# A change to a kernel

A Trainium2 kernel in raw Bass. Each change is traced through the code before it is run; then its result is given, and at the end why.

## The inputs

From the reference program:

~~~python
kernel_name = 'mk_xattn_ffn_d1_seqx_r4_0881f4'
~~~

The reference program's inputs, by name, type and shape:

~~~text
x: float32 [4, 512, 512]
ctx_512: float32 [4, 512, 128]
L0_xattn_Wq: float32 [128, 128]
L0_xattn_Wk: float32 [128, 128]
L0_xattn_gamma_raw: float32 []
L0_ffn_router_weight: float32 [16, 512]
L0_ffn_router_bias: float32 [16]
L0_ffn_gate_up_proj: float32 [16, 512, 1024]
L0_ffn_gate_up_proj_bias: float32 [16, 1024]
L0_ffn_down_proj: float32 [16, 512, 512]
L0_ffn_down_proj_bias: float32 [16, 512]
~~~

## The kernel

This version passes the check below. Parts that the changes do not touch are left out, as marked.

~~~python
import concourse.bass as bass
from concourse import mybir
from contextlib import ExitStack
P = 128
NB, N, H = 4, 512, 512
C = 128
HEADS = 4
E, TOP_K, D = 16, 4, 512
RT = N // P
NT = NB * RT
TOKENS = NB * N
HC = H // P
KEEP = max(1, int(N * 0.3))
SIM_SCALE = 1.0 / ((C // HEADS) ** 0.5 * HEADS)
ALPHA, LIMIT = 1.702, 7.0
EPS = 1e-5
NEG = -3.0e38
GAINS = (0.8, 0.7, 0.6, 0.5, 0.4, 0.3)
QUANTILE, DENSITY = 0.54, 0.345
AIM = KEEP - 4.5
BIG = 2.0 ** 100
UNROLL = 4
TILES = -(-(TOKENS * TOP_K // P + E - 1) // UNROLL) * UNROLL
SLOTS = E * TOKENS
GU = 2 * D
WIDE = GU + H
TABLE = TILES + 4
LAPS = TILES // UNROLL
SURE = TOKENS * TOP_K // P // UNROLL - 1
FIELDS = {"expert": (0, 4, E - 1), "buffer": (0, 1, 1), "early_0": (4, 1, 1), "early_1": (5, 1, 1),
# ... lines 31 to 33 left out
HALF = HC // 2
RAW = (32 * HALF + 16, 32 * HALF)
def xattn_moe_kernel(nc, x, ctx_in, wq, wk, gamma_raw, rw, rb, gup, gupb, dwn, dwnb, out):
    f32r = mybir.dt.float32r
    fp32, u32, i32 = mybir.dt.float32, mybir.dt.uint32, mybir.dt.int32
    ALU = mybir.AluOpType
    ACT = mybir.ActivationFunctionType
    AX = mybir.AxisListType
    x_v = x.rearrange("b (r p) h -> p (b r) h", p=P)
    ctx_v = ctx_in.rearrange("b (r p) c -> p (b r) c", p=P)
    out_v = out.rearrange("b n h -> (b n) h")
    gup_v = gup.rearrange("e (c p) d -> e p c d", p=P)
    dwn_v = dwn.rearrange("e (c p) h -> e p c h", p=P)
    xn_d = nc.dram_tensor("xn_rows", [TOKENS + P, H], fp32, kind="Internal").ap()
    acc_d = nc.dram_tensor("acc_rows", [TOKENS + P, H], fp32, kind="Internal").ap()
    slot_d = nc.dram_tensor("slot_rows", [SLOTS + P, 2], u32, kind="Internal").ap()
    ctx = ExitStack()
    with ctx:
        def sb(name, shape, dt=fp32):
            return ctx.enter_context(nc.sbuf_tensor(name, shape, dt))
        def sem(name):
            return ctx.enter_context(nc.semaphore(name))
        banks = [ctx.enter_context(nc.psum_tensor(f"bank{i}", [P, 512], fp32)) for i in range(2)]
        bank67 = [ctx.enter_context(nc.psum_tensor(f"bank{i}", [P, 512], fp32)) for i in range(2, 4)]
        psG = [ctx.enter_context(nc.psum_tensor(f"gate_up_ps{i}", [P, GU], fp32)) for i in range(2)]
        ps_q, ps_k = banks
        ps_s = bank67
        ps_t = [psG[0][:, 0:512], psG[0][:, 512:1024]]
        ps_bd = [psG[1][:, 0:512], psG[0][:, 512:1024]]
        ps_m = psG[1][:, 512:1024]
        ps_logit = ps_m[:, 0:RT * E]
        ps_rank = ps_m[:, 64:64 + RT * E]
        ps_rw = ps_m[:, 128:128 + HC * E]
        ps_ok = ps_bd[0][:, 0:RT]
        ps_scT = ps_t[0][0:E, :]
        ps_x, ps_h = banks
        ps_y = bank67
        raw_w = sb("raw_w", [P, HC, WIDE])
        bgu = sb("bgu", [P, 3, GU])
        gslot = sb("gslot", [P, UNROLL, 2], u32)
        aslot = sb("aslot", [P, UNROLL, 2], u32)
        ident = sb("ident", [P, P])
        tile_tab = sb("tile_tab", [1, 2, TABLE], i32)
        laps_tab = sb("laps_tab", [1, 1], i32)
        slot_i = sb("slot_i", [P, NT * TOP_K], u32)
        payload = sb("payload", [P, NT * TOP_K, 2], u32)
        at = -(-nc.sbuf_base // 64) * 64
        half_bytes = 2 * HC * WIDE * 4
        w = nc.alloc_sbuf_tensor_at("w", [P, 2, 2, HC, WIDE], f32r, offset=at)
        even_half = sb("even_half", [P, half_bytes // 4 + 16])
        free = [at + 2 * half_bytes]
        def tile_sb(name, shape, dt=fp32):
            n = 4
            for d in shape[1:]:
                n *= d
            t = nc.alloc_sbuf_tensor_at(name, shape, dt, offset=free[0])
            free[0] += -(-n // 64) * 64
            return t
        xg = tile_sb("xg", [P, UNROLL, H])
        xh, xl = tile_sb("xh", [P, 2, H], f32r), tile_sb("xl", [P, 2, H], f32r)
        gu = tile_sb("gu", [P, GU])
        gc, uc = tile_sb("gc", [P, D]), tile_sb("uc", [P, D])
        sg, h1 = tile_sb("sg", [P, D]), tile_sb("h1", [P, D])
        hb = tile_sb("hb", [P, 2, D])
        hh, hl = tile_sb("hh", [P, 2, D], f32r), tile_sb("hl", [P, 2, D], f32r)
        yb = tile_sb("yb", [P, 2, H])
        x_sb = sb("x_sb", [P, NT, H])
        ctx_sb = sb("ctx_sb", [P, NT, C])
        wq_sb, wk_sb = sb("wq_sb", [P, C]), sb("wk_sb", [P, C])
        wqT, wkT = sb("wqT", [P, C]), sb("wkT", [P, C])
        rw_sb = sb("rw_sb", [E, H])
        rwT = sb("rwT", [P, HC * E])
        rb_sb = sb("rb_sb", [P, E])
        bd_sb = sb("bd_sb", [E, H])
        lower = sb("lower", [P, P])
        ones = sb("ones", [P, P])
        iota_e = sb("iota_e", [P, E])
        slot0_e = sb("slot0_e", [P, E])
        token_id = sb("token_id", [P, NT], i32)
        gam = sb("gam", [P, 4])
        eps_c = sb("eps_c", [P, 1])
        ctxT, qT, kT = sb("ctxT", [P, N]), sb("qT", [P, N]), sb("kT", [P, N])
        sim = sb("sim", [P, 2, RT, N])
        work = sb("work", [P, 2, N])
        junk = sb("junk", [P, RT, N], mybir.dt.bfloat16)
        minus_big = sb("minus_big", [P, 1])
        iota8 = sb("iota8", [P, 8])
        top8 = sb("top8", [P, RT, 8])
        pick = sb("pick", [P, RT, 8])
        above = sb("above", [P, RT])
        okv = sb("okv", [P, RT])
        okf = sb("okf", [P, 1])
        oki = sb("oki", [P, 1], i32)
        guess = sb("guess", [P, RT])
        nguess = sb("nguess", [P, 2, RT])
        slope = sb("slope", [P, 2, RT])
        signs = sb("signs", [P, 2, RT])
        step_u = sb("step_u", [P, 2, RT])
        st1 = sb("st1", [P, 2, RT, 6])
        mv1 = sb("mv1", [P, 2, RT, 2])
        sd1 = sb("sd1", [P, 2, RT])
        thr = sb("thr", [P, RT])
        A = sb("A", [P, RT, N])
        pads = (SLOTS + P) // P
        pad_i = A[:, 0, 0:pads].bitcast(i32)
        pad_rows = A[:].rearrange("p r n -> p (r n)")[:, N:N + 2 * pads].bitcast(i32).rearrange("p (a t) -> p a t", t=2)
        zero_rows = A[:, 3, :]
        x1 = sb("x1", [P, RT, N])
        xn2 = sb("xn2", [P, RT, N])
        xn2T = sb("xn2T", [P, RT, N])
        st = sb("st", [P, RT, 6])
        mv = sb("mv", [P, RT, 2])
        sd = sb("sd", [P, RT])
        rs = sb("rs", [P, RT])
        s1, b1 = sb("s1", [P, 2, RT]), sb("b1", [P, 2, RT])
        r2, b2 = sb("r2", [P, RT]), sb("b2", [P, RT])
        logit = sb("logit", [P, RT, E])
        best = sb("best", [P, RT, 8])
        best_i = sb("best_i", [P, RT, 8], u32)
        ek = sb("ek", [P, RT, TOP_K])
        dl = sb("dl", [P, RT, TOP_K])
        ex = sb("ex", [P, RT, TOP_K])
        ex_n = sb("ex_n", [P, RT, TOP_K])
        den = sb("den", [P, RT])
        score = sb("score", [P, RT, TOP_K])
        hot = sb("hot", [P, RT, TOP_K, E])
        hotv = sb("hotv", [P, RT, TOP_K, E])
        onehot = sb("onehot", [P, RT, E])
        before = sb("before", [P, NT + 1, E])
        dense = sb("dense", [P, RT, E])
        denseT = sb("denseT", [E, RT * P])
        pos = sb("pos", [P, RT, E])
        posk = sb("posk", [P, RT, TOP_K])
        base_out = xn2
        cnt = sb("cnt", [1, E])
        jtab = sb("jtab", [1, E])
        til = sb("til", [1, E])
        cum = sb("cum", [1, 2, E])
        ttab = sb("ttab", [1, TABLE])
        flat_a, flat_x = A[0:1].rearrange("p r n -> p (r n)"), xn2T[0:1].rearrange("p r n -> p (r n)")
        cmp_t = flat_a[:, 0:TABLE * E].rearrange("p (t e) -> p t e", e=E)
        tf = flat_a[:, TABLE * E:TABLE * (E + 8)].rearrange("p (w t) -> p w t", w=8)
        cmp_w = flat_x[:, 0:TABLE * E].rearrange("p (t e) -> p t e", e=E)
        word_f = flat_x[:, TABLE * (E + 1) + E * E:TABLE * (E + 3) + E * E].rearrange("p (w t) -> p w t", w=2)
        ncmp = flat_x[:, TABLE * E:TABLE * E + E * E].rearrange("p (t e) -> p t e", e=E)
        lapj = sb("lapj", [1, LAPS])
        S = {}
        for name in ("const_in", "ctx_in_s", "ctx_rest_in", "pad_out", "pool_c", "dve_c", "wT_ps", "wT_done", "gam_done",
                     "ctxT_ps", "ctxT_done", "q_ps", "k_ps", "qk_done", "s_ps", "s_done", "sig_done",
                     "a_done", "at_ps", "x1_done", "var1", "sd1", "aff1", "base_done", "var2", "sd2", "aff2",
                     "xn2_done", "xn2_out", "xt_ps", "xt_done", "logit_ps", "dl_done", "ex_done", "hot_done",
                     "rank_ps", "dense_done", "scT_ps", "scT_done", "bd_ps", "bo_done", "acc_out", "slots_done",
                     "payload_done", "scat", "chain", "cnt_ps", "table_done", "guess_done", "counted", "moved", "ok_done", "ok_ps",
                     "raw_in0", "raw_in1", "hi_done", "lo_done", "xT_ps", "xh_done", "xl_done", "gu_ps", "gu_read", "gc_done", "sg_done",
                     "h_done", "hT_ps", "hh_done", "hl_done", "y_ps", "y_done", "added",
                     "fin", "all_added", "achain", "pchain", "turn"):
            S[name] = sem(name)
        x_in = [sem(f"x_in{b}") for b in range(NB)]
        gslot_in = [sem(f"gslot_in{k}") for k in range(UNROLL)]
        aslot_in = [sem(f"aslot_in{k}") for k in range(UNROLL)]
        gathered = [sem(f"gathered{k}") for k in range(UNROLL)]
        def known(T, below=1):
            return isinstance(T, int) and T < below
        def word(eng, row, T):
            cell = tile_tab[0:1, row, T:T + 1] if isinstance(T, int) else tile_tab[0:1, row, bass.ds(T, 1)]
            return eng.value_load(cell, min_val=0, max_val=(1 << 24) - 1)
        def field(eng, value, name):
            at_bit, bits, most = FIELDS[name]
            return nc.s_assert_within(eng.snap((value >> at_bit) & ((1 << bits) - 1)), 0, most,
                                      skip_runtime_bounds_check_because="the table is built within these bounds")
        def final_lap(eng):
            return eng.value_load(laps_tab[0:1, 0:1], min_val=SURE, max_val=LAPS - 1)
        def slot_count(T, k):
            return 16 * ((T - k) // UNROLL + 1) if isinstance(T, int) else 4 * (T - k) + 16
        block = ctx.enter_context(nc.Block())
        @block.sync
        def _(sp):
            sp.dma_start(wq_sb[:], wq).then_inc(S["const_in"], 16)
            sp.dma_start(wk_sb[:], wk).then_inc(S["const_in"], 16)
            sp.dma_start(ctx_sb[:, 0:RT, :], ctx_v[:, 0:RT, :]).then_inc(S["ctx_in_s"], 16)
            sp.dma_start(rw_sb[:], rw).then_inc(S["const_in"], 16)
            sp.dma_start(bd_sb[:], dwnb).then_inc(S["const_in"], 16)
            sp.dma_start(rb_sb[:], rb.rearrange("(a e) -> a e", a=1).broadcast_to([P, E])).then_inc(S["const_in"], 16)
            sp.dma_start(gam[:, 0:1], gamma_raw.rearrange("(a e) -> a e", a=1).broadcast_to([P, 1])).then_inc(S["const_in"], 16)
            sp.dma_start(ctx_sb[:, RT:NT, :], ctx_v[:, RT:NT, :]).then_inc(S["ctx_rest_in"], 16)
            for b in range(NB):
                sp.dma_start(x_sb[:, b * RT:(b + 1) * RT, :], x_v[:, b * RT:(b + 1) * RT, :]).then_inc(x_in[b], 16)
            sp.wait_ge(S["dve_c"], 3)
            sp.dma_start(slot_d.rearrange("(p a) t -> p a t", p=P), pad_rows.bitcast(u32)).then_inc(S["pad_out"], 16)
            sp.dma_start(xn_d[TOKENS:TOKENS + P, :], zero_rows).then_inc(S["pad_out"], 16)
            sp.dma_start(acc_d[TOKENS:TOKENS + P, :], zero_rows).then_inc(S["pad_out"], 16)
            def load_half(e, h, bias_at, trio=0, j=0):
                gate_up, down, bias = (gup_v[e], dwn_v[e], gupb[e:e + 1, :]) if isinstance(e, int) else (
                    gup_v[bass.ds(e, 1)].rearrange("a p c d -> p (a c) d"),
                    dwn_v[bass.ds(e, 1)].rearrange("a p c d -> p (a c) d"), gupb[bass.ds(e, 1), :])
                done, at = S[f"raw_in{h}"], RAW[h] * (e if isinstance(e, int) else j)
                for c in range(HALF * h, HALF * (h + 1)):
                    if c % HALF:
                        if not isinstance(e, int):
                            sp.wait_ge(done, 3 * RAW[h] * trio + at)
                        elif e >= 2:
                            sp.wait_ge(done, at)
                    sp.dma_start(raw_w[:, c, 0:GU], gate_up[:, c, :]).then_inc(done, 16)
                    sp.dma_start(raw_w[:, c, GU:WIDE], down[:, c, :]).then_inc(done, 16)
                    at += 32
                    if c == 0:
                        sp.dma_start(bgu[:, bias_at, :], bias.broadcast_to([P, GU])).then_inc(done, 16)
                        at += 16
            load_half(0, 0, 0)
            load_half(0, 1, 0)
            for b in range(NB):
                rows = slice(b * N, (b + 1) * N)
                if b >= 2:
                    sp.wait_ge(S["lo_done"], HALF * (b - 1))
                    load_half(1, b - 2, 1)
                sp.wait_ge(S["xn2_done"], RT * (b + 1))
                sp.dma_start(xn_d[rows, :].rearrange("(r p) h -> p r h", p=P), xn2[:]).then_inc(S["xn2_out"], 16)
                sp.wait_ge(S["bo_done"], RT * (b + 1))
                sp.dma_start(acc_d[rows, :].rearrange("(r p) h -> p r h", p=P), base_out[:]).then_inc(S["acc_out"], 16)
            for e in range(2, min(4, E)):
                for h in range(2):
                    sp.wait_ge(S["lo_done"], HC * (e - 1) + HALF * (h + 1))
                    load_half(e, h, e % 3)
            with sp.Fori(1, (E - 1) // 3) as trio:
                for j in range(1, 4):
                    for h in range(2):
                        sp.wait_ge(S["lo_done"], HC * 3 * trio + (HC * (j - 1) + HALF * (h + 1)))
                        load_half(3 * trio + j, h, j % 3, trio, j)
            sp.wait_ge(S["all_added"], 1)
            sp.dma_start(out_v, acc_d[0:TOKENS, :]).then_inc(S["fin"], 16)
            sp.wait_ge(S["fin"], 16)
        @block.gpsimd
        def _(pool):
            c = S["pool_c"]
            pool.memset(ident[:], 0.0).then_inc(c, 1)
            pool.memset(lower[:], 1.0).then_inc(c, 1)
# ... lines 270 to 273 left out
            pool.affine_select(out=lower[:], in_=lower[:], compare_op=ALU.is_gt, fill=0.0, base=0,
                               pattern=[[1, P]], channel_multiplier=-1).then_inc(c, 1)
            kw = dict(allow_small_or_imprecise_dtypes=True)
            pool.iota(iota_e[:], pattern=[[1, E]], base=0, channel_multiplier=0, **kw).then_inc(c, 1)
            pool.iota(slot0_e[:], pattern=[[TOKENS, E]], base=0, channel_multiplier=0, **kw).then_inc(c, 1)
            pool.iota(token_id[:], pattern=[[P, NT]], base=0, channel_multiplier=1).then_inc(c, 1)
            pool.iota(pad_i, pattern=[[1, (SLOTS + P) // P]], base=0, channel_multiplier=1).then_inc(c, 1)
            pool.iota(jtab[:], pattern=[[P, E]], base=0, channel_multiplier=0, **kw).then_inc(c, 1)
# ... lines 282 to 285 left out
            def link(ins):
                n[0] += 1
                ins.then_inc(S["pchain"], 1)
                pool.wait_ge(S["pchain"], n[0])
            scattered = [0]
            def scatter(batches, count):
                for k in range(scattered[0], min(scattered[0] + count, batches * RT * TOP_K)):
                    if k == 0:
                        pool.wait_ge(S["pad_out"], 48)
                    if k % (RT * TOP_K) == 0:
                        pool.wait_ge(S["payload_done"], k // (RT * TOP_K) + 1)
                    pool.indirect_dma_start(slot_d, bass.IndirectOffsetOnAxis(slot_i[:, k:k + 1], 0),
                                            payload[:, k, :], None).then_inc(S["scat"], 16)
                    scattered[0] += 1
# ... lines 300 to 321 left out
            def gather(T, k):
                pool.wait_ge(gslot_in[k], slot_count(T, k))
                if not known(T, UNROLL):
                    pool.wait_ge(S["xT_ps"], T - UNROLL + 1)
                pool.sem_inc(S["turn"], 1)
                pool.indirect_dma_start(xg[:, k, :], None, xn_d,
                                        bass.IndirectOffsetOnAxis(gslot[:, k, 0:1], 0)).then_inc(gathered[k], 16)
            def add(T, k):
                pool.wait_ge(S["y_done"], T + 1)
                if not known(T):
                    pool.wait_ge(S["added"], 16 * T)
                pool.sem_inc(S["turn"], 1)
                pool.indirect_dma_start(acc_d, bass.IndirectOffsetOnAxis(aslot[:, k, 0:1], 0),
                                        yb[:, k % 2, :], None, compute_op=ALU.add).then_inc(S["added"], 16)
            def step(T, k):
                gather(T + 2, (k + 2) % UNROLL)
                if not known(T):
                    add(T - 1, (k - 1) % UNROLL)
# ... lines 340 to 357 left out
        def _(act):
            n = [0]
            def link(ins):
                n[0] += 1
                ins.then_inc(S["achain"], 1)
                act.wait_ge(S["achain"], n[0])
            act.wait_ge(S["const_in"], 96)
            nc.scalar.activation(gam[:, 1:2], gam[:, 0:1], ACT.Sigmoid).then_inc(S["gam_done"], 1)
            def ctx_copy(b):
                act.wait_ge(S["ctxT_ps"], b + 1)
                if b:
                    act.wait_ge(S["k_ps"], b)
                nc.scalar.copy(ctxT[:], ps_q[:]).then_inc(S["ctxT_done"], 1)
            def qk_copy(b):
                if b:
                    act.wait_ge(S["s_ps"], RT * b)
                act.wait_ge(S["q_ps"], b + 1)
                nc.scalar.copy(qT[:], ps_q[:]).then_inc(S["qk_done"], 1)
                act.wait_ge(S["k_ps"], b + 1)
                nc.scalar.copy(kT[:], ps_k[:]).then_inc(S["qk_done"], 1)
            def scores(b):
                for r in range(RT):
                    i = RT * b + r
                    act.wait_ge(S["s_ps"], i + 1)
                    if b >= 2:
                        act.wait_ge(S["a_done"], RT * (b - 1))
                    nc.scalar.copy(sim[:, b % 2, r, :], ps_s[i % 2][:]).then_inc(S["s_done"], 1)
            def deviations(b):
                act.wait_ge(S["var1"], b + 1)
                nc.scalar.activation(sd1[:], mv1[:, :, :, 1], ACT.Sqrt, bias=eps_c[:]).then_inc(S["sd1"], 1)
            def search(b):
                act.wait_ge(S["guess_done"], b + 1)
                if b:
                    act.wait_ge(S["counted"], RT * len(GAINS) * b)
                for it in range(len(GAINS)):
                    beside_search(b, it)
                    for r in range(RT):
                        if it and r % 2 == 0:
                            act.wait_ge(S["moved"], 2 * (len(GAINS) * b + it - 1) + r // 2 + 1)
                        nc.scalar.activation(junk[:, r, :], sim[:, b % 2, r, :], ACT.Sign, bias=nguess[:, b % 2, r:r + 1],
                                             accum_out=signs[:, b % 2, r:r + 1]).then_inc(S["counted"], 1)
            def gates(b):
                if b:
                    act.wait_ge(S["x1_done"], RT * b)
                    act.wait_ge(S["at_ps"], RT * b)
                else:
                    act.wait_ge(S["pad_out"], 48)
                for r in range(RT):
                    nc.scalar.activation(A[:, r, :], sim[:, b % 2, r, :], ACT.Sigmoid, scale=SIM_SCALE).then_inc(S["sig_done"], 1)
                act.wait_ge(S["aff1"], b + 1)
                for r in range(RT):
                    nc.scalar.activation(x_sb[:, RT * b + r, :], x_sb[:, RT * b + r, :], ACT.Identity,
                                         bias=b1[:, b % 2, r:r + 1], scale=s1[:, b % 2, r:r + 1]).then_inc(S["base_done"], 1)
            def norm(b):
# ... lines 412 to 422 left out
                for r in range(RT):
                    act.wait_ge(S["xt_ps"], RT * b + r + 1)
                    nc.scalar.copy(xn2T[:, r, :], ps_t[r % 2]).then_inc(S["xt_done"], 1)
            def exponentials(b):
                act.wait_ge(S["dl_done"], b + 1)
                nc.scalar.activation(ex[:], dl[:], ACT.Sigmoid).then_inc(S["ex_done"], 1)
                nc.scalar.activation(ex_n[:], dl[:], ACT.Sigmoid, scale=-1.0).then_inc(S["ex_done"], 1)
            def routed(b):
                act.wait_ge(S["scT_ps"], b + 1)
                if b:
                    act.wait_ge(S["bd_ps"], RT * b)
                nc.scalar.copy(denseT[:], ps_scT).then_inc(S["scT_done"], 1)
# ... lines 435 to 471 left out
            act.wait_ge(S["acc_out"], 16 * NB)
            act.wait_ge(S["xn2_out"], 16 * NB)
            act.wait_ge(S["bo_done"], NT)
            def load_slots(tile, k, buf, done):
                act.dma_start(buf[:, k, :], slot_d[bass.ds(tile * P, P), :]).then_inc(done[k], 16)
            def high_x(T, k):
                act.wait_ge(S["xT_ps"], T + 1)
                if not known(T, 2):
                    act.wait_ge(S["gu_ps"], T - 1)
                nc.scalar.copy(xh[:, k % 2, :], ps_x[:]).then_inc(S["xh_done"], 1)
            def high_h(T, k):
                act.wait_ge(S["hT_ps"], T + 1)
                if not known(T, 2):
                    act.wait_ge(S["y_ps"], T)
                nc.scalar.copy(hh[:, k % 2, :], ps_h[:]).then_inc(S["hh_done"], 1)
            def sigmoid(T, k):
                act.wait_ge(S["gc_done"], T + 1)
                if not known(T):
                    act.wait_ge(S["h_done"], T)
                nc.scalar.activation(sg[:], gc[:], ACT.Sigmoid, scale=ALPHA).then_inc(S["sg_done"], 1)
            def scale_y(T, k):
                act.wait_ge(aslot_in[k], slot_count(T, k))
                act.wait_ge(S["y_ps"], T + 2)
                if not known(T, 2):
                    act.wait_ge(S["added"], 16 * (T - 1))
                nc.scalar.mul(yb[:, k % 2, :], ps_y[k % 2][:],
                              aslot[:, k, 1:2].bitcast(fp32)).then_inc(S["y_done"], 1)
            def split_high(own, when):
                for h in range(2):
                    with act.If(field(act, own, f"{when}_{h}")):
                        buf = 1 - field(act, own, "buffer")
                        act.wait_ge(S[f"raw_in{h}"], RAW[h] * field(act, own, "expert") + 2 * RAW[h])
                        act.wait_ge(S["y_ps"], field(act, own, "start") + 1)
                        for c in range(HALF * h, HALF * (h + 1)):
                            nc.scalar.copy(w[:, bass.ds(buf, 1), 0, c, :].rearrange("p a d -> p (a d)"),
                                           raw_w[:, c, :]).then_inc(S["hi_done"], 1)
            def step(T, k):
                own, offs = word(act, 0, T), word(act, 1, T)
                load_slots(field(act, offs, "slots_3"), (k + 3) % UNROLL, gslot, gslot_in)
                if not known(T):
                    high_h(T - 1, (k - 1) % UNROLL)
                high_x(T + 1, (k + 1) % UNROLL)
                split_high(own, "early")
                sigmoid(T, k)
                if not known(T):
                    scale_y(T - 1, (k - 1) % UNROLL)
                split_high(own, "late")
                if not known(T, 3):
                    act.wait_ge(S["added"], 16 * (T - 2))
                load_slots(field(act, offs, "slots_1"), (k + 1) % UNROLL, aslot, aslot_in)
            load_slots(0, 0, gslot, gslot_in)
            load_slots(0, 0, aslot, aslot_in)
            act.wait_ge(S["table_done"], 1)
            final = final_lap(act)
            load_slots(field(act, word(act, 1, TABLE - 3 + 1), "slots_1"), 1, gslot, gslot_in)
            high_x(0, 0)
            load_slots(field(act, word(act, 1, TABLE - 3 + 2), "slots_1"), 2, gslot, gslot_in)
            for T in range(UNROLL * SURE):
                step(T, T % UNROLL)
            with act.Fori(SURE, final + 1) as lap:
                for k in range(UNROLL):
                    step(UNROLL * lap + k, k)
            high_h(UNROLL * final + (UNROLL - 1), UNROLL - 1)
            scale_y(UNROLL * final + (UNROLL - 1), UNROLL - 1)
        @block.tensor
        def _(pe):
            T_ = nc.tensor.transpose
            pe.wait_ge(S["pool_c"], 5)
            pe.wait_ge(S["const_in"], 96)
            T_(ps_k[:, 0:P], wq_sb[:], ident[:])
            T_(ps_k[:, P:2 * P], wk_sb[:], ident[:])
            for c in range(HC):
                last = T_(ps_rw[:, c * E:(c + 1) * E], rw_sb[:, c * P:(c + 1) * P], ident[0:E, 0:E])
            last.then_inc(S["wT_ps"], 1)
            pe.wait_ge(S["ctx_in_s"], 16)
            def project(b):
                if b:
                    pe.wait_ge(S["qk_done"], 2 * b)
                if b == 1:
                    pe.wait_ge(S["ctx_rest_in"], 16)
                for r in range(RT):
                    last = T_(ps_q[:, r * P:(r + 1) * P], ctx_sb[:, b * RT + r, :], ident[:])
                last.then_inc(S["ctxT_ps"], 1)
                pe.wait_ge(S["ctxT_done"], b + 1)
                if b == 0:
                    pe.wait_ge(S["wT_done"], 3)
                nc.tensor.matmul(ps_q[:], wqT[:], ctxT[:], start=True, stop=True).then_inc(S["q_ps"], 1)
                nc.tensor.matmul(ps_k[:], wkT[:], ctxT[:], start=True, stop=True).then_inc(S["k_ps"], 1)
            def scores(b):
                pe.wait_ge(S["qk_done"], 2 * b + 2)
                for r in range(RT):
                    i = RT * b + r
                    if i >= 2:
                        pe.wait_ge(S["s_done"], i - 1)
                    nc.tensor.matmul(ps_s[i % 2][:], qT[:, r * P:(r + 1) * P], kT[:], start=True, stop=True).then_inc(S["s_ps"], 1)
            def router_products(b, r):
                pe.wait_ge(S["xt_done"], RT * b + r + 1)
                for c in range(HC):
                    last = nc.tensor.matmul(ps_logit[:, r * E:(r + 1) * E], xn2T[:, r, c * P:(c + 1) * P],
                                            rwT[:, c * E:(c + 1) * E], start=(c == 0), stop=(c == HC - 1))
                return last
            def count_ok(b):
                pe.wait_ge(S["ok_done"], b + 1)
                if b >= 2:
                    pe.wait_ge(S["bo_done"], RT * (b - 1))
                nc.tensor.matmul(ps_ok, ones[:], okv[:], start=True, stop=True).then_inc(S["ok_ps"], 1)
            for b in range(2):
                project(b)
                scores(b)
            count_ok(0)
            for b in range(NB):
                if b + 2 < NB:
                    project(b + 2)
                pe.wait_ge(S["a_done"], RT * (b + 1))
                if b:
                    pe.wait_ge(S["scT_done"], b)
                if b:
                    pe.wait_ge(S["bo_done"], RT * b)
                for r in range(RT):
                    i = RT * b + r
                    if i >= 2:
                        pe.wait_ge(S["x1_done"], i - 1)
                    for j in range(RT):
                        last = T_(ps_t[r % 2][:, j * P:(j + 1) * P], A[:, j, r * P:(r + 1) * P], ident[:])
                    last.then_inc(S["at_ps"], 1)
                if b + 2 < NB:
                    scores(b + 2)
                pe.wait_ge(S["x1_done"], RT * (b + 1))
                if b:
                    pe.wait_ge(S["payload_done"], b)
                for r in range(RT):
                    i = RT * b + r
                    pe.wait_ge(S["xn2_done"], i + 1)
                    if i >= 2:
                        pe.wait_ge(S["xt_done"], i - 1)
                    for c in range(HC):
                        last = T_(ps_t[r % 2][:, c * P:(c + 1) * P], xn2[:, r, c * P:(c + 1) * P], ident[:])
                    last.then_inc(S["xt_ps"], 1)
                    if r:
                        router_products(b, r - 1)
                router_products(b, RT - 1).then_inc(S["logit_ps"], 1)
                if b + 1 < NB:
                    count_ok(b + 1)
                pe.wait_ge(S["hot_done"], b + 1)
                nc.tensor.matmul(ps_rank, lower[:], onehot[:].rearrange("p r e -> p (r e)"), start=True, stop=False)
                nc.tensor.matmul(ps_rank, ones[:], before[:, b * RT:(b + 1) * RT, :].rearrange("p r e -> p (r e)"),
                                 start=False, stop=True).then_inc(S["rank_ps"], 1)
                pe.wait_ge(S["dense_done"], b + 1)
                pe.wait_ge(S["payload_done"], b + 1)
                for r in range(RT):
                    last = T_(ps_scT[:, r * P:(r + 1) * P], dense[:, r, :], ident[:])
                last.then_inc(S["scT_ps"], 1)
                pe.wait_ge(S["scT_done"], b + 1)
                if b == NB - 1:
                    nc.tensor.matmul(ps_rank[:, 0:E], ones[:], before[:, NT, :], start=True, stop=True).then_inc(S["cnt_ps"], 1)
                for r in range(RT):
                    i = RT * b + r
                    if i >= 2:
                        pe.wait_ge(S["bo_done"], i - 1)
                    nc.tensor.matmul(ps_bd[r % 2], denseT[:, r * P:(r + 1) * P], bd_sb[:], start=True, stop=True).then_inc(S["bd_ps"], 1)
            pe.sem_inc(S["y_ps"], 1)
            pe.wait_ge(S["bo_done"], NT)
            def tr_x(T, k):
                pe.wait_ge(gathered[k], slot_count(T, k))
                if not known(T):
                    pe.wait_ge(S["xl_done"], T)
                for c in range(HC):
                    last = T_(ps_x[:, c * P:(c + 1) * P], xg[:, k, c * P:(c + 1) * P], ident[:])
                last.then_inc(S["xT_ps"], 1)
            def tr_h(T, k):
                pe.wait_ge(S["h_done"], T + 1)
                if not known(T):
                    pe.wait_ge(S["hl_done"], T)
                for c in range(HC):
                    last = T_(ps_h[:, c * P:(c + 1) * P], hb[:, k % 2, c * P:(c + 1) * P], ident[:])
                last.then_inc(S["hT_ps"], 1)
            def product(out_ps, high, low, buf, cols):
                n_mm = 3 * HC
                m = 0
                for c in range(HC):
                    rows = slice(c * P, (c + 1) * P)
                    for lhs, part in ((high, 0), (high, 1), (low, 0)):
                        last = nc.tensor.matmul(out_ps, lhs[:, rows],
                                                w[:, bass.ds(buf, 1), part, c, cols].rearrange("p a d -> p (a d)"),
                                                start=(m == 0), stop=(m == n_mm - 1))
                        m += 1
                return last
            def gate_up(T, k, half, buf):
                cols = slice(half * 512, (half + 1) * 512)
                last = product(psG[k % 2][:, cols], xh[:, k % 2, :], xl[:, k % 2, :], buf, cols)
                if half:
                    last.then_inc(S["gu_ps"], 1)
            def down(T, k, buf):
                pe.wait_ge(S["hl_done"], T + 1)
                if not known(T, 2):
                    pe.wait_ge(S["y_done"], T - 1)
                product(ps_y[k % 2][:], hh[:, k % 2, :], hl[:, k % 2, :], buf, slice(GU, WIDE)).then_inc(S["y_ps"], 1)
            def step(T, k):
                own = word(pe, 0, T)
                buf, need = field(pe, own, "buffer"), HC * field(pe, own, "expert") + HC
                pe.wait_ge(S["lo_done"], need)
                pe.wait_ge(S["xl_done"], T + 1)
                if not known(T, 2):
                    pe.wait_ge(S["gu_read"], T - 1)
                gate_up(T, k, 0, buf)
                if not known(T):
                    tr_h(T - 1, (k - 1) % UNROLL)
                tr_x(T + 1, (k + 1) % UNROLL)
                gate_up(T, k, 1, buf)
                if not known(T):
                    down(T - 1, (k - 1) % UNROLL, field(pe, own, "buffer_before"))
            tr_x(0, 0)
            pe.wait_ge(S["table_done"], 1)
            final = final_lap(pe)
            for T in range(UNROLL * SURE):
                step(T, T % UNROLL)
            with pe.Fori(SURE, final + 1) as lap:
                for k in range(UNROLL):
                    step(UNROLL * lap + k, k)
            last_tile = UNROLL * final + (UNROLL - 1)
            buf = field(pe, word(pe, 0, last_tile), "buffer")
            tr_h(last_tile, UNROLL - 1)
            down(last_tile, UNROLL - 1, buf)
        @block.vector
        def _(dve):
            n = [0]
            V = nc.vector
            def link(ins):
                n[0] += 1
                ins.then_inc(S["chain"], 1)
                dve.wait_ge(S["chain"], n[0])
            def send(ins):
                n[0] += 1
                ins.then_inc(S["chain"], 1)
            def join():
                dve.wait_ge(S["chain"], n[0])
            dve.wait_ge(S["pool_c"], 13)
            link(V.memset(pad_rows, 0))
            link(V.memset(minus_big[:], -BIG))
            V.memset(zero_rows, 0.0).then_inc(S["dve_c"], 1)
            V.memset(eps_c[:], EPS).then_inc(S["dve_c"], 1)
            V.tensor_scalar(pad_rows[:, :, 0], pad_i, P - 1, TOKENS, ALU.bitwise_and, ALU.bitwise_or).then_inc(S["dve_c"], 1)
            V.memset(before[:, 0, :], 0.0).then_inc(S["dve_c"], 1)
            V.tensor_copy(payload[:, :, 0].rearrange("p (i k) -> p i k", k=TOP_K),
                          token_id[:].bitcast(u32).unsqueeze(2).broadcast_to([P, NT, TOP_K])).then_inc(S["dve_c"], 1)
            dve.wait_ge(S["wT_ps"], 1)
            V.tensor_copy(wqT[:], ps_k[:, 0:P]).then_inc(S["wT_done"], 1)
            V.tensor_copy(wkT[:], ps_k[:, P:2 * P]).then_inc(S["wT_done"], 1)
            V.tensor_copy(rwT[:], ps_rw).then_inc(S["wT_done"], 1)
            dve.wait_ge(S["gam_done"], 1)
            link(V.tensor_scalar(gam[:, 2:3], gam[:, 1:2], 0.5, None, ALU.mult))
            link(V.tensor_scalar(gam[:, 3:4], gam[:, 1:2], -1.0, 1.0, ALU.mult, ALU.add))
            def x_statistics(b):
                dve.wait_ge(x_in[b], 16)
                for r in range(RT):
                    send(V.bn_stats(st1[:, 1, r, :], x_sb[:, b * RT + r, :]))
            def sim_statistics(b):
                for r in range(RT):
                    dve.wait_ge(S["s_done"], RT * b + r + 1)
                    send(V.bn_stats(st1[:, 0, r, :], sim[:, b % 2, r, :]))
                join()
                for w in range(2):
                    for r in range(RT):
                        ins = V.bn_aggr(mv1[:, w, r, :], st1[:, w, r, :])
                        if w == 0 or r < RT - 1:
                            send(ins)
                join()
                ins.then_inc(S["var1"], 1)
            def first_guess(b):
                dve.wait_ge(S["sd1"], b + 1)
                send(V.tensor_scalar(slope[:, b % 2, :], sd1[:, 0, :], 1.0 / (N * DENSITY), None, ALU.mult))
                V.scalar_tensor_tensor(out=nguess[:, b % 2, :], in0=sd1[:, 0, :], scalar=-QUANTILE, in1=mv1[:, 0, :, 0],
                                       op0=ALU.mult, op1=ALU.subtract).then_inc(S["guess_done"], 1)
                link(V.reciprocal(rs[:], sd1[:, 1, :]))
                link(V.tensor_scalar(rs[:], rs[:], gam[:, 3:4], None, ALU.mult))
                link(V.scalar_tensor_tensor(out=b1[:, b % 2, :], in0=mv1[:, 1, :, 0], scalar=-1.0, in1=rs[:],
                                            op0=ALU.mult, op1=ALU.mult))
                V.tensor_scalar(s1[:, b % 2, :], rs[:], 1.0, None, ALU.add).then_inc(S["aff1"], 1)
            def thresholds(b):
                dve.wait_ge(S["moved"], 2 * len(GAINS) * (b + 1))
                link(V.tensor_scalar(guess[:], nguess[:, b % 2, :], -1.0, None, ALU.mult))
                for pair in range(0, RT, 2):
                    for r in (pair, pair + 1):
                        send(V.scalar_tensor_tensor(out=work[:, r % 2, :], in0=sim[:, b % 2, r, :], scalar=guess[:, r:r + 1],
                                                    in1=minus_big[:].broadcast_to([P, N]), op0=ALU.is_ge, op1=ALU.mult,
                                                    accum_out=above[:, r:r + 1]))
                    join()
                    for r in (pair, pair + 1):
                        send(V.tensor_tensor(work[:, r % 2, :], work[:, r % 2, :], sim[:, b % 2, r, :], ALU.add))
                    join()
                    for r in (pair, pair + 1):
                        send(V.max(top8[:, r, :], work[:, r % 2, :]))
                    join()
                link(V.tensor_scalar(above[:], above[:], 1.0 / BIG, float(KEEP - 1), ALU.mult, ALU.add))
                link(V.tensor_tensor(pick[:], iota8[:].unsqueeze(1).broadcast_to([P, RT, 8]),
                                     above[:].unsqueeze(2).broadcast_to([P, RT, 8]), ALU.is_equal))
                V.tensor_reduce(okv[:], pick[:], AX.X, ALU.add).then_inc(S["ok_done"], 1)
                dve.wait_ge(S["ok_done"], b + 1)
                link(V.tensor_tensor(pick[:], pick[:], top8[:], ALU.mult))
                link(V.tensor_reduce(thr[:], pick[:], AX.X, ALU.add))
                dve.wait_ge(S["ok_ps"], b + 1)
                link(V.tensor_reduce(okf[:], ps_ok, AX.X, ALU.add))
                link(V.tensor_scalar(oki[:], okf[:], float(P * RT), None, ALU.is_lt))
                failed = dve.value_load(oki[0:1, 0:1], min_val=0, max_val=1)
                with dve.If(failed):
                    for r in range(RT):
                        V.tensor_copy(work[:, 0, :], sim[:, b % 2, r, :])
                        dve.drain()
                        with dve.Fori(0, (KEEP - 1) // 8):
                            V.max(top8[:, r, :], work[:, 0, :])
                            dve.drain()
                            V.match_replace(work[:, 0, :], top8[:, r, :], work[:, 0, :], NEG)
                            dve.drain()
                        V.max(top8[:, r, :], work[:, 0, :])
# ... lines 786 to 788 left out
            def add_bias(b, r):
                dve.wait_ge(S["xn2_out"], 16 * b + 16)
                dve.wait_ge(S["bd_ps"], RT * b + r + 1)
                V.tensor_tensor(base_out[:, r, :], ps_bd[r % 2], x1[:, r, :], ALU.add).then_inc(S["bo_done"], 1)
# ... lines 793 to 808 left out
            for b in range(NB):
# ... lines 810 to 826 left out
                for r in range(RT):
                    dve.wait_ge(S["at_ps"], RT * b + r + 1)
                    V.scalar_tensor_tensor(out=x1[:, r, :], in0=ps_t[r % 2], scalar=gam[:, 2:3],
                                           in1=x_sb[:, RT * b + r, :], op0=ALU.mult, op1=ALU.add).then_inc(S["x1_done"], 1)
                dve.wait_ge(S["x1_done"], RT * (b + 1))
# ... lines 832 to 851 left out
                link(V.tensor_tensor(logit[:], ps_logit.rearrange("p (r e) -> p r e", e=E),
                                     rb_sb[:].unsqueeze(1).broadcast_to([P, RT, E]), ALU.add))
                for r in range(RT):
                    send(V.max(best[:, r, :], logit[:, r, :]))
                join()
                for r in range(RT):
                    send(V.max_index(best_i[:, r, :], best[:, r, :], logit[:, r, :]))
                V.tensor_tensor(dl[:], best[:, :, 0:TOP_K], best[:, :, 0:1].broadcast_to([P, RT, TOP_K]),
                                ALU.subtract).then_inc(S["dl_done"], 1)
                join()
                link(V.tensor_copy(ek[:], best_i[:, :, 0:TOP_K]))
                link(V.tensor_tensor(hot[:].rearrange("p r k e -> p (r k) e"),
                                     iota_e[:].unsqueeze(1).broadcast_to([P, RT * TOP_K, E]),
                                     ek[:].rearrange("p r k -> p (r k)").unsqueeze(2).broadcast_to([P, RT * TOP_K, E]),
                                     ALU.is_equal))
                link(V.tensor_reduce(onehot[:], hot[:].rearrange("p r k e -> p r e k"), AX.X, ALU.add))
# ... lines 868 to 877 left out
                link(V.reciprocal(den[:], den[:]))
                link(V.tensor_tensor(score[:], ex[:], den[:].unsqueeze(2).broadcast_to([P, RT, TOP_K]), ALU.mult))
                link(V.tensor_tensor(hotv[:].rearrange("p r k e -> p (r k) e"), hot[:].rearrange("p r k e -> p (r k) e"),
                                     score[:].rearrange("p r k -> p (r k)").unsqueeze(2).broadcast_to([P, RT * TOP_K, E]),
                                     ALU.mult))
                V.tensor_reduce(dense[:], hotv[:].rearrange("p r k e -> p r e k"), AX.X, ALU.add).then_inc(S["dense_done"], 1)
                dve.wait_ge(S["dense_done"], b + 1)
                dve.wait_ge(S["rank_ps"], b + 1)
                link(V.tensor_tensor(pos[:], ps_rank.rearrange("p (r e) -> p r e", e=E),
                                     slot0_e[:].unsqueeze(1).broadcast_to([P, RT, E]), ALU.add))
                for r in range(RT):
                    send(V.tensor_tensor(hotv[:, r], hot[:, r], pos[:, r, :].unsqueeze(1).broadcast_to([P, TOP_K, E]), ALU.mult))
                join()
                link(V.tensor_reduce(posk[:], hotv[:], AX.X, ALU.add))
# ... lines 892 to 895 left out
            link(V.tensor_copy(cnt[:], ps_rank[0:1, 0:E]))
            link(V.tensor_tensor(ncmp, cnt[:].unsqueeze(2).broadcast_to([1, E, E]),
                                 jtab[:].unsqueeze(1).broadcast_to([1, E, E]), ALU.is_gt))
            link(V.tensor_reduce(til[:], ncmp, AX.X, ALU.add))
            link(V.tensor_scalar(til[:], til[:], 1.0, None, ALU.max))
# ... lines 901 to 910 left out
            link(V.tensor_scalar(laps_tab[:], tf[:, 0, 0:1], -1.0, None, ALU.add))
            link(V.tensor_tensor(cmp_t, ttab[:].unsqueeze(2).broadcast_to([1, TABLE, E]),
                                 cum[:, src, :].unsqueeze(1).broadcast_to([1, TABLE, E]), ALU.is_ge))
            link(V.tensor_reduce(tf[:, 0, :], cmp_t, AX.X, ALU.add))
            add_bias(NB - 1, 2)
            add_bias(NB - 1, 3)
            link(V.tensor_tensor(cmp_w, cmp_t, til[:].unsqueeze(1).broadcast_to([1, TABLE, E]), ALU.mult))
            link(V.tensor_reduce(tf[:, 1, :], cmp_w, AX.X, ALU.add))
            link(V.tensor_scalar(tf[:, 2, :], tf[:, 0, :], 3.0, None, ALU.is_ge))
# ... lines 920 to 931 left out
            def put(name, value, into):
                return V.scalar_tensor_tensor(out=into, in0=value, scalar=float(1 << FIELDS[name][0]), in1=into,
                                              op0=ALU.mult, op1=ALU.add)
# ... lines 935 to 968 left out
            def low_x(T, k):
                dve.wait_ge(S["xh_done"], T + 1)
                V.tensor_tensor(xl[:, k % 2, :], ps_x[:], xh[:, k % 2, :].bitcast(fp32),
                                ALU.subtract).then_inc(S["xl_done"], 1)
            def low_h(T, k):
                dve.wait_ge(S["hh_done"], T + 1)
                V.tensor_tensor(hl[:, k % 2, :], ps_h[:], hh[:, k % 2, :].bitcast(fp32),
                                ALU.subtract).then_inc(S["hl_done"], 1)
# ... lines 977 to 993 left out
            def split_low(own):
                for h in range(2):
                    early, late = FIELDS[f"early_{h}"][0], FIELDS[f"late_{h}"][0]
                    with dve.If(dve.snap(((own >> early) & 1) + ((own >> late) & 1))):
                        buf = dve.snap(1 - field(dve, own, "buffer"), min_val=0, max_val=1)
                        need = HC * field(dve, own, "expert") + HC
                        for c in range(HALF * h, HALF * (h + 1)):
                            dve.wait_ge(S["hi_done"], need + (c + 1))
                            V.tensor_tensor(w[:, bass.ds(buf, 1), 1, c, :].rearrange("p a d -> p (a d)"), raw_w[:, c, :],
                                            w[:, bass.ds(buf, 1), 0, c, :].rearrange("p a d -> p (a d)").bitcast(fp32),
                                            ALU.subtract).then_inc(S["lo_done"], 1)
            def step(T, k):
                own = word(dve, 0, T)
                if not known(T):
                    low_h(T - 1, (k - 1) % UNROLL)
                low_x(T + 1, (k + 1) % UNROLL)
                gate(T, k, field(dve, own, "bias"))
                split_low(own)
# ... lines 1012 to 1019 left out
_INS = ["x", "ctx_512", "L0_xattn_Wq", "L0_xattn_Wk", "L0_xattn_gamma_raw", "L0_ffn_router_weight",
        "L0_ffn_router_bias", "L0_ffn_gate_up_proj", "L0_ffn_gate_up_proj_bias", "L0_ffn_down_proj",
        "L0_ffn_down_proj_bias"]
_OUTS = [((4, 512, 512), "float32")]
def kernel(**inputs):
# ... lines 1025 to 1030 left out
    for name in _INS:
        a = _np.ascontiguousarray(_np.atleast_1d(_np.asarray(inputs[name])))
        arrays[f"in_{name}_dram"] = a
        args.append(nc.dram_tensor(f"in_{name}_dram", a.shape, _mybir.dt.from_np(a.dtype), kind="ExternalInput").ap())
    for i, (shape, dtype) in enumerate(_OUTS):
        dt = _mybir.dt.from_np(_np.dtype(dtype))
        args.append(nc.dram_tensor(f"out_{i}_dram", shape, dt, kind="ExternalOutput").ap())
# ... lines 1038 to 1041 left out
~~~

## The check

Each version is built for the chip and then run in the instruction-level simulator with its race detector on. The run must end, and the outputs must be finite and agree with the reference within bounds. A version can fail by a data race, a semaphore race, a deadlock, NaN or inf, wrong values, a read of memory that it has not written, or a refusal by the build. The simulator fills memory that was never written with NaN and refuses most reads of bytes that still belong to an earlier tile. The race detector takes semaphore waits and drains, with what follows from them, as order. Queue order serves between TensorE's matmuls and transposes, except in the row-tile case below; on another engine it does not order a compute instruction's write after an earlier compute instruction's read, whatever the distance. It also counts as data races, when nothing orders them, two engines on one PSUM bank and 32-partition quadrant, reads included; two matmuls from different row tiles of one tiling mode into one bank and quadrant; and two Pool instructions in which different Q7 cores both read or both write the same 16 partitions, the cores being counted from each operand's start partition. A wait on an engine's compute instruction covers its earlier compute instructions. Most reads of SBUF or PSUM bytes last written under another tensor's name are refused, padding included.

## Change 1, to the kernel above

~~~diff
--- before.py
+++ after.py
@@ -104,6 +104,7 @@
         rw_sb = sb("rw_sb", [E, H])
         rwT = sb("rwT", [P, HC * E])
         rb_sb = sb("rb_sb", [P, E])
+        filler = sb("filler", [P, 512], f32r)
         bd_sb = sb("bd_sb", [E, H])
         lower = sb("lower", [P, P])
         ones = sb("ones", [P, P])
@@ -178,7 +179,7 @@
         ncmp = flat_x[:, TABLE * E:TABLE * E + E * E].rearrange("p (t e) -> p t e", e=E)
         lapj = sb("lapj", [1, LAPS])
         S = {}
-        for name in ("const_in", "ctx_in_s", "ctx_rest_in", "pad_out", "pool_c", "dve_c", "wT_ps", "wT_done", "gam_done",
+        for name in ("const_in", "ctx_in_s", "ctx_rest_in", "pad_out", "pool_c", "dve_c", "filler_done", "wT_ps", "wT_done", "gam_done",
                      "ctxT_ps", "ctxT_done", "q_ps", "k_ps", "qk_done", "s_ps", "s_done", "sig_done",
                      "a_done", "at_ps", "x1_done", "var1", "sd1", "aff1", "base_done", "var2", "sd2", "aff2",
                      "xn2_done", "xn2_out", "xt_ps", "xt_done", "logit_ps", "dl_done", "ex_done", "hot_done",
@@ -537,6 +538,7 @@
         def _(pe):
             T_ = nc.tensor.transpose
             pe.wait_ge(S["pool_c"], 5)
+            pe.wait_ge(S["filler_done"], 1)
             pe.wait_ge(S["const_in"], 96)
             T_(ps_k[:, 0:P], wq_sb[:], ident[:])
             T_(ps_k[:, P:2 * P], wk_sb[:], ident[:])
@@ -570,6 +572,9 @@
                     last = nc.tensor.matmul(ps_logit[:, r * E:(r + 1) * E], xn2T[:, r, c * P:(c + 1) * P],
                                             rwT[:, c * E:(c + 1) * E], start=(c == 0), stop=(c == HC - 1))
                 return last
+            def hold_clock(times):
+                for _ in range(times):
+                    nc.tensor.matmul(ps_t[1], filler[:, 0:P], filler[:], start=True, stop=True)
             def count_ok(b):
                 pe.wait_ge(S["ok_done"], b + 1)
                 if b >= 2:
@@ -599,6 +604,7 @@
                 pe.wait_ge(S["x1_done"], RT * (b + 1))
                 if b:
                     pe.wait_ge(S["payload_done"], b)
+                hold_clock(10)
                 for r in range(RT):
                     i = RT * b + r
                     pe.wait_ge(S["xn2_done"], i + 1)
@@ -612,10 +618,12 @@
                 router_products(b, RT - 1).then_inc(S["logit_ps"], 1)
                 if b + 1 < NB:
                     count_ok(b + 1)
+                hold_clock(8)
                 pe.wait_ge(S["hot_done"], b + 1)
                 nc.tensor.matmul(ps_rank, lower[:], onehot[:].rearrange("p r e -> p (r e)"), start=True, stop=False)
                 nc.tensor.matmul(ps_rank, ones[:], before[:, b * RT:(b + 1) * RT, :].rearrange("p r e -> p (r e)"),
                                  start=False, stop=True).then_inc(S["rank_ps"], 1)
+                hold_clock(8)
                 pe.wait_ge(S["dense_done"], b + 1)
                 pe.wait_ge(S["payload_done"], b + 1)
                 for r in range(RT):
@@ -714,6 +722,7 @@
             V.memset(before[:, 0, :], 0.0).then_inc(S["dve_c"], 1)
             V.tensor_copy(payload[:, :, 0].rearrange("p (i k) -> p i k", k=TOP_K),
                           token_id[:].bitcast(u32).unsqueeze(2).broadcast_to([P, NT, TOP_K])).then_inc(S["dve_c"], 1)
+            V.tensor_copy(filler[:], token_id[:, 0:1].broadcast_to([P, 512])).then_inc(S["filler_done"], 1)
             dve.wait_ge(S["wT_ps"], 1)
             V.tensor_copy(wqT[:], ps_k[:, 0:P]).then_inc(S["wT_done"], 1)
             V.tensor_copy(wkT[:], ps_k[:, P:2 * P]).then_inc(S["wT_done"], 1)
~~~

### Trace

1. Hunks in order.
 - `filler`: `[P, 512]` f32r, 2048 bytes, placed between `rb_sb` and `bd_sb`. Every later `sb` tensor moves up by 2048 bytes.
 - New semaphore `filler_done`.
 - PE waits `filler_done >= 1` before its first transposes.
 - `hold_clock` issues start/stop matmuls into `ps_t[1]`, which is `psG[0][:, 512:1024]`, the same bank as `ps_bd[1]`.
 - Three calls per batch: 10 before the `xn2` transposes, 8 before the `hot_done` wait, 8 after `rank_ps`.
 - DVE writes `filler` from `token_id[:, 0:1]` and increments `filler_done`.

2. Can the new wait hang? DVE reaches the copy after `dve.wait_ge(S["pool_c"], 13)` and its own links. Its first wait on PE, `dve.wait_ge(S["wT_ps"], 1)`, comes after the copy. One increment meets one wait, so there is no cycle. The `dve_c` count that SP waits on is unchanged.

3. Is `token_id` written by then? The `payload` copy just before reads it behind the same wait. The iota is printed; some Pool instructions around it are left out. By the printed order it is about eighth of 13. The source step of 0 has the form of `minus_big[:].broadcast_to([P, N])`. int32 converts to 0..127 in f32r, so products are finite. All 512 columns are written before PE reads them.

4. Is the matmul legal? Stationary 128x128 and moving 128x512 are both f32r, and the fp32 output is 2048 bytes, one bank. `start=True` clears bits in that bank only; rank, logits and cnt live in `psG[1][:, 512:1024]` and are untouched.

5. First call: who last read the bank? DVE's x1 instructions read `ps_t[r % 2]`. PE has waited `x1_done >= RT * (b + 1)`: 4 at b=0, 12 at b=2, 16 at b=3. Older `ps_bd[1]` reads are covered by `bo_done >= RT * b` (12 at b=3). `scores(b + 2)` uses `ps_s`. The r=1 transposes then overwrite the filler result in TensorE order.

6. Second call: ACT copies `ps_t[1]` at r=1 and r=3. Does any copy remain open? `router_products(b, RT - 1)` waits `xt_done >= RT * b + 4`, i.e. 4, 8, 12, 16, which includes r=3. `count_ok` writes `ps_bd[0]`, another bank. DVE reading `ps_logit` meanwhile is also in another bank.

7. Third call: no `ps_bd[1]` product of this batch has been issued. The r=1 product comes after `scT_done`, and it overwrites. The next batch waits `bo_done` before touching the bank. The rank group has already closed with `stop=True`.

8. The shift matters more, since `w` buffer 1 and the tiles overlay the tensors after `even_half`. Offsets from the second half of `w`, to about 64 bytes: buffer 1 is 0..49152, `xg` 49152..57344, tiles end at 94208. Before, `bd_sb` ended near 47424 and `eps_c` near 48704. Now `filler` is 45376..47424, `bd_sb` 47424..49472, `lower`/`ones` to 50496, the iotas to 50688, `gam`/`eps_c` to 50752. So `xg[:, 0]`, 49152..51200, newly overlaps them.

9. Can `gather(0, 0)` hit one still in use? It waits `gslot_in[0]`, whose load ACT issues after `acc_out`, `xn2_out` and `act.wait_ge(S["bo_done"], NT)`. `bo_done` 16 follows all `bd_ps`, hence PE's `bd_sb`, `ones`, `lower` and `filler` reads. DVE's `iota_e`, `slot0_e` and `gam` uses precede `add_bias(NB - 1, 3)`. ACT's own earlier bias reads feed DVE before that. Slots 1 and 2 load after `table_done`.

10. Do other tiles hit live table data? `xh` and later tiles are written after `table_done`. `A` moves to about 82400..90592 and `x1` to 98784; both merely meet different tiles. `xn2`, `xn2T` and the count tables lay beyond 94208 and move further out. Part of the table code is left out; the offsets do not depend on it.

11. Space, small tensors rounded to 32 bytes. Before `x_sb`: 24576+12288+64+512+672+32+256+512 = 38912, plus `even_half` 49216 = 88128. From `x_sb` through `eps_c` 48704; through `thr` 80352; four 8192 arrays give 113120; through `score` 114304; through `before` 117696; `dense`, `denseT`, `pos`, `posk` 120320; the rest 121088. Sum 209216, now 211264. The Trainium skill's SBUF page gives about 208 KiB usable: about 1,500 bytes remain, if the base is near 0. The semaphores number a little over 100, below the 256 on the core, of which some are reserved.

12. Forecast: no fault found. The riskiest access is the filler matmul in the bank shared by `ps_t[1]` and `ps_bd[1]`, closed by the `x1_done` wait and the `xt_done` wait in `router_products`. The overlay shift is closed by ACT's `bo_done >= NT`. The remaining doubt is the tight space.

Verdict before the run: it passes the check (chance of passing: 90 in 100).

### Result

The version passed the check. It also gave the right result on a Trainium2 chip.

## Why change 1 passed

A near version failed with a data race:

~~~text
RaceCondition: Single-core race (core 0)
WRITE(x_sb) without proper synchronization with prior op WRITE(w_49) which is DVE instruction #8, but this WRITE is only synchronized with DVE instructions through #0. The current op is SDMA packets on HWDGE queue of SP (qSPDynamicHW) engines 0,1,2,3,4,5,6,7,8,9,10,11,12,13,14,15 (#8 on engine 0).
Prior Instruction I-31229 : DVE TensorCopy out=[dt.float32r@w_49_set+12288:[[24576, 128], [1, 512]]] in=[dt.int32@token_id_set:[[16, 128], [0, 512]]]  update:S[filler_done]++1
[cut]
~~~

From that version to this one:

~~~diff
--- before.py
+++ after.py
@@ -105,4 +105,5 @@
         rwT = sb("rwT", [P, HC * E])
         rb_sb = sb("rb_sb", [P, E])
+        filler = sb("filler", [P, 512], f32r)
         bd_sb = sb("bd_sb", [E, H])
         lower = sb("lower", [P, P])
@@ -574,5 +575,5 @@
             def hold_clock(times):
                 for _ in range(times):
-                    nc.tensor.matmul(ps_t[1], w[:, 1, 0, 0, 0:P], w[:, 1, 0, 0, 0:512], start=True, stop=True)
+                    nc.tensor.matmul(ps_t[1], filler[:, 0:P], filler[:], start=True, stop=True)
             def count_ok(b):
                 pe.wait_ge(S["ok_done"], b + 1)
@@ -722,5 +723,5 @@
             V.tensor_copy(payload[:, :, 0].rearrange("p (i k) -> p i k", k=TOP_K),
                           token_id[:].bitcast(u32).unsqueeze(2).broadcast_to([P, NT, TOP_K])).then_inc(S["dve_c"], 1)
-            V.tensor_copy(w[:, 1, 0, 0, 0:512], token_id[:, 0:1].broadcast_to([P, 512])).then_inc(S["filler_done"], 1)
+            V.tensor_copy(filler[:], token_id[:, 0:1].broadcast_to([P, 512])).then_inc(S["filler_done"], 1)
             dve.wait_ge(S["wT_ps"], 1)
             V.tensor_copy(wqT[:], ps_k[:, 0:P]).then_inc(S["wT_done"], 1)
~~~

The easiest way to break this change was the place chosen for the filler bytes. `w` is laid by hand over the tensors after `even_half`, and its buffer 1 starts within 64 bytes of `x_sb`.

The near version wrote `w[:, 1, 0, 0, 0:512]`. Its message puts the DVE TensorCopy at element 12288 of `w_49`, byte 49152, which is the start of buffer 1. SP loads `x_sb[:, b * RT:(b + 1) * RT, :]` with no wait on DVE before it, hence "only synchronized with DVE instructions through #0".

The deciding rule is in the checker's text and the message: two writes to the same bytes need an order from semaphore waits or drains, except where TensorE's queue order serves.

`filler = sb("filler", [P, 512], f32r)` gives the data its own 2048 bytes, 45376 past the start of `x_sb`, which no early DMA touches. Buffer 1 of `w` still covers them. ACT passes `act.wait_ge(S["bo_done"], NT)` before it writes buffer 1, and DVE's low halves there follow `hi_done`. Buffer 0, which SP's `lo_done` waits in the batch loop show to be filled earlier, lies over `even_half` and not over `filler`. By then every filler matmul has finished.

The shared bank of `ps_t[1]` and `ps_bd[1]` is kept by the `x1_done`, `xt_done` and `bo_done` waits on PE.

The trace in hindsight. The forecast was right. Steps 8 and 9 decided it: they place `filler` inside buffer 1 of `w` and close the overlay with `bo_done` at 16. Steps 5 to 7 close the bank.

Step 11 is false in "a little over 100": the printed names give 77, plus 4 `x_in` and 12 per-slot semaphores, 93 in all. Its bytes recount correctly: 209216 + 2048 = 211264, leaving about 1,500 of about 212,800.

Step 3's place of `token_id` among the Pool instructions and step 10's table code rest partly on left-out lines. The result settles the space doubt, and no race or unwritten read was found.

To carry over. When scratch data is added to a kernel that lays one tensor over others by hand, check which early loads write the same bytes under another name. For a separate scratch tensor, also recompute which later overlay covers it and every tensor moved behind it, and find the wait that orders them.
